# A change to a kernel

A Trainium2 kernel in Tile for eight cores. Each change is traced through the code before it is run; then its result is given, and at the end why.

## The inputs

From the reference program:

~~~python
kernel_name = 'mk_adj_resnorm_d2_adj_r2_b72ab8'
_drawn_inputs = setup_float32
def setup_float32(seed: int=0):
    np.random.seed(seed)
    _w = jnp.asarray
    def _rec_inputs():
        import jax
        import jax.numpy as jnp
        _gk = jax.random.key(0)
        x = -0.0002928 + 1 * jax.random.normal(jax.random.fold_in(_gk, 1), (128, 128, 256), jnp.float32)
        _a = jax.random.bernoulli(jax.random.fold_in(_gk, 2), 0.0625, (128, 128, 128))
        _a = jnp.logical_or(_a, jnp.swapaxes(_a, -1, -2))
        _a = jnp.logical_or(_a, jnp.eye(128, dtype=bool))
        _af = _a.astype(jnp.float32)
        _af = _af * jax.random.uniform(jax.random.fold_in(_gk, 3), (128, 128, 128), jnp.float32, 0.05, 1)
        adj = _af
        return (x, adj)
    x, adj = _rec_inputs()
    def _L0_gnn_setup():
        import jax, jax.numpy as jnp
        import numpy as np
        B, N, DIN, DOUT, K = (4, 1024, 256, 256, 3)
        key = jax.random.key(0)
        ks = jax.random.split(key, 8)
        X = jax.random.normal(ks[0], (B, N, DIN), dtype=jnp.float32)
        A = jax.random.uniform(ks[1], (B, N, N), dtype=jnp.float32)
        Wv = jax.random.normal(ks[2], (DIN, DOUT), dtype=jnp.float32) * 0.02
        bv = jax.random.normal(ks[3], (DOUT,), dtype=jnp.float32) * 0.02
        aw = jax.random.normal(ks[4], (2 * DOUT, 1), dtype=jnp.float32) * 0.05
        ab = jax.random.normal(ks[5], (1,), dtype=jnp.float32) * 0.05
        Wk = jax.random.normal(ks[6], (K, DIN, DOUT), dtype=jnp.float32) * 0.02
        bk = jax.random.normal(ks[7], (K, DOUT), dtype=jnp.float32) * 0.02
        return {'X': X, 'A': A, 'Wv': Wv, 'bv': bv, 'aw': aw, 'ab': ab, 'Wk': Wk, 'bk': bk}
    _L0_gnn_all = _L0_gnn_setup()
    _L0_gnn_in = {k: v for k, v in _L0_gnn_all.items() if k in ('Wv', 'bv', 'aw', 'ab', 'Wk', 'bk')}
    del _L0_gnn_all
    def _L1_gnn_setup():
        import jax, jax.numpy as jnp
        import numpy as np
        EPS = 1e-06
        key = jax.random.key(0)
        k1, k2, k3 = jax.random.split(key, 3)
        B, N, F, O = (8, 2048, 256, 256)
        x = jax.random.normal(k1, (B, N, F), dtype=jnp.float32)
        adj = jax.random.uniform(k2, (B, N, N), dtype=jnp.float32)
        W = jax.random.normal(k3, (O, 2 * F), dtype=jnp.float32) * (1.0 / np.sqrt(2 * F))
        return {'x': x, 'adj': adj, 'W': W}
    _L1_gnn_all = _L1_gnn_setup()
    _L1_gnn_in = {k: v for k, v in _L1_gnn_all.items() if k in ('W',)}
    del _L1_gnn_all
    return {'x': x, 'adj': adj, 'L0_gnn_Wv': _L0_gnn_in['Wv'], 'L0_gnn_bv': _L0_gnn_in['bv'], 'L0_gnn_aw': _L0_gnn_in['aw'], 'L0_gnn_ab': _L0_gnn_in['ab'], 'L0_gnn_Wk': _L0_gnn_in['Wk'], 'L0_gnn_bk': _L0_gnn_in['bk'], 'L1_gnn_W': _L1_gnn_in['W']}
def setup_float32(seed=0):
    import zlib
    import numpy as np
    out = dict(_drawn_inputs(seed))
    spreads = {}
    factors = {'L0_gnn_Wv': 4.412, 'L0_gnn_bv': 23.531, 'L0_gnn_aw': 4.499}
    for name, (base, spread) in spreads.items():
        noise = np.random.default_rng([zlib.crc32(name.encode()), seed]).standard_normal(out[name].shape)
        drawn = base * np.exp(spread * noise) if base else spread * noise
        out[name] = jnp.asarray(drawn.astype(out[name].dtype))
    for name, factor in factors.items():
        out[name] = (out[name] * factor).astype(out[name].dtype)
    return out
def setup_inputs():
    return {k: jnp.asarray(v).astype(jnp.bfloat16) for k, v in setup_float32(0).items()}
~~~

## The kernel

This version passes the check below.

~~~python
import concourse.bass as bass
from concourse import mybir
from concourse.libnrt import (
    PhysicalAddress,
    get_dma_mask_from_physical,
    logical_to_physical_core_id,
)
AF = mybir.ActivationFunctionType
OP = mybir.AluOpType
BF = mybir.dt.bfloat16
FP = mybir.dt.float32
ENG = mybir.EngineType
NB = 16
NP = NB // 2
NG = NB // 4
D = 256
N = 128
ORDER = """
w.0 w.1 w.2 w.3 w.4 w.5 w.6 w.7 w.8 w.9 w.10 w.11 w.12 xp.0 vt w.13 xc.0 vc w.14 v xp.1 vb dg.0 xc.1 tz.0.2 dd.0
te.0.2 ha.0 da.0 da.1 bb p2.0 bc qa.0 p2c.0 tm.0.2 p2.3 ta.0.2 p2.2 ts.0.2 tz.8.4 tl.0.2 ti.0.2 p2.4 te.8.4
tn.0.2 qa.5 p2c.4 qb.0 p2c.2 tz.4.4 tm.8.4 xb.2 qc.0 ta.8.4 xb.0 ts.8.4 hb.0 te.4.4 tl.8.4 p2.5 r.0 ti.8.4 ha.4
p2c.5 ra.0 tn.8.4 qa.4 tm.4.4 qb.5 ta.4.4 qb.4 rs.0 qc.5 dg.1 ha.5 dd.1 rr.0 tz.2.2 xb.4 qc.4 y0.0 ts.4.4 hb.5
te.2.2 hb.4 y1.0 xb.5 r.5 a0.0 a1.0 ac0.0 tz.12.4 r.4 ac1.0 ra.5 ra.4 p2c.3 tl.4.4 qa.2 tm.2.2 te.12.4 rs.5
ti.4.4 ta.2.2 o0.0 tn.4.4 o1.0 da.2 rr.5 rs.4 qb.2 z.0 ha.2 y0.5 qc.2 ts.2.2 za.0 qa.3 tm.12.4 rr.4 y1.5 a0.5
tl.2.2 hb.2 y0.4 ta.12.4 ac0.5 a1.5 qb.3 r.2 ac1.5 a0.4 o0.5 zs.0 qc.3 ra.2 ti.2.2 o1.5 tn.2.2 zr.0 ha.3 y1.4
ac0.4 rs.2 n1.0 hb.3 n0.0 a1.4 rr.2 z.5 ts.12.4 p2.1 r.3 sd.0 y0.2 o0.4 ac1.4 ra.3 zs.5 p2c.1 a0.2 o1.4 ac0.2
y1.2 zr.5 qa.1 tl.12.4 z.4 rs.3 qb.1 n1.5 o0.2 za.4 rr.3 n0.5 a1.2 qc.1 zs.4 ha.1 ac1.2 sd.5 y0.3 hb.1 zr.4 o1.2
r.1 n1.4 p2.6 n0.4 z.2 y1.3 sd.4 ti.12.4 ra.1 p2c.6 a0.3 za.2 tn.12.4 a1.3 ac0.3 qa.6 rs.1 ac1.3 qb.6 o0.3 zs.2
rr.1 o1.3 qc.6 y0.1 ha.6 zr.2 z.3 n1.2 hb.6 y1.1 a0.1 n0.2 a1.1 r.6 ac0.1 p2.7 sd.2 ac1.1 zs.3 o0.1 da.3 p2c.7
o1.1 rs.6 zr.3 qa.7 z.1 n1.3 rr.6 qb.7 ha.7 n0.3 qc.7 y0.6 sd.3 zs.1 hb.7 a0.6 r.7 zr.1 ac0.6 y1.6 n1.1 rs.7
o0.6 n0.1 rr.7 a1.6 z0.6 sd.1 ac1.6 y0.7 zs0.6 o1.6 a0.7 y1.7 zr0.6 z1.6 a1.7 ac0.7 n0.6 zs1.6 sd0.6 o0.7 zr1.6
z0.7 ac1.7 n1.6 zs0.7 sd1.6 o1.7 zr0.7 z1.7 n0.7 zs1.7 sd0.7 zr1.7 n1.7 sd1.7
""".split()
ALPHA_ON_DVE = {0, 8}
SPLIT = {6, 7}
RES_ON_POOL = {0, 1, 2, 3, 5}
Z_BY_ACT = {0, 2, 4}
R_BY_ACT = {1, 3}
BIAS_BY_MAX = {0, 2, 4, 5}
XB_ON_DVE = {0}
RA_ON_DVE = {1, 5}
ZA_ON_DVE = {4}
P2_ON_DVE = {4}
Q_ON_DVE = set()
AD_ON_DVE = {0}
RR_BY_ACT = set()
ZR_BY_ACT = {10}
XT_ON_DVE = set()
YA_ON_DVE = set()
def input_shard_spec():
    b = ("core_a", "core_b", "hbm")
    return {"x": (b, None, None), "adj": (b, None, None)}
def kernel(tc, ins, outs):
    nc = tc.nc
    x, adj, out = ins["x"], ins["adj"], outs[0]
    Wv, bv, aw, ab = ins["L0_gnn_Wv"], ins["L0_gnn_bv"], ins["L0_gnn_aw"], ins["L0_gnn_ab"]
    Wk, bk, W1 = ins["L0_gnn_Wk"], ins["L0_gnn_bk"], ins["L1_gnn_W"]
    with (
        tc.sbuf_pool(name="const", bufs=1) as cp,
        tc.sbuf_pool(name="work", bufs=6) as wp,
        tc.psum_pool(name="pt", bufs=2) as pt,
        tc.psum_pool(name="pm", bufs=6) as pm,
    ):
        chunks = [c for p in range(NP) for c in ([(p, 0, 1), (p, 1, 1)] if p in SPLIT else [(p, 0, 2)])]
        stage = {c: cp.tile([N, 8, c[2], D], BF, name=f"stage{c[0]}{c[1]}") for c in chunks}
        res = {c: cp.tile([N, c[2], D], BF, name=f"res{c[0]}{c[1]}") for c in chunks}
        xT = cp.tile([N, 2, NB * N], BF, name="xT")
        xn = cp.tile([N, NB, D], BF, name="xn")
        ajT = cp.tile([N, NB, N], BF, name="ajT")
        adT = cp.tile([N, NB + 1, N], BF, name="adT")
        wk = cp.tile([N, 3, 2, D], BF, name="wk")
        wvT = cp.tile([N, 2, D], BF, name="wvT")
        w1T = cp.tile([N, 4, D], BF, name="w1T")
        bks = cp.tile([N, D], BF, name="bks")
        rows = cp.tile([6, N], BF, name="rows")
        abb = cp.tile([N, 1], BF, name="abb")
        ones = cp.tile([N, N], BF, name="ones")
        tT = cp.tile([N, NB, N], BF, name="tT")
        eps5 = cp.tile([N, 1], FP, name="eps5")
        mhalf = cp.tile([N, 2], FP, name="mhalf")
        xflat = x.rearrange("b n d -> (b n) d")
        aflat = adj.rearrange("b i j -> (b i) j")
        xr = x.rearrange("b n d -> n b d")
        nc.vector.memset(ones[:], 1.0)
        nc.vector.memset(bks[:], 0.0)
        nc.vector.memset(eps5[:], 1e-5)
        nc.vector.memset(mhalf[:], -0.5)
        def ld_xT(q, b0, nb):
            rs = slice(b0 * N, (b0 + nb) * N)
            q.dma_start_transpose(out=xT[:, :, rs], in_=xflat[rs, :])
        def ld_aT(b0, nb):
            nc.sync.dma_start_transpose(out=ajT[:, b0:b0 + nb, :], in_=aflat[b0 * N:(b0 + nb) * N, :])
        nc.scalar.dma_start(out=xn[:, 0:2, :], in_=xr[:, 0:2, :])
        nc.sync.dma_start_transpose(out=wvT[:], in_=Wv[:, :])
        nc.gpsimd.dma_start(out=rows[0:4, :], in_=aw.rearrange("(k o) u -> k (o u)", k=4))
        nc.gpsimd.dma_start(out=rows[4:6, :], in_=bv.rearrange("(k o) -> k o", k=2))
        nc.scalar.dma_start(out=xn[:, 2:4, :], in_=xr[:, 2:4, :])
        wkr = Wk.rearrange("k (c p) o -> p k c o", p=N)
        nc.scalar.preload_act_table_set("natural_log_exp_and_others")
        nc.scalar.dma_start(out=wk[:, 1:3, :, :], in_=wkr[:, 1:3, :, :])
        nc.scalar.dma_start(out=wk[:, 0:1, :, :], in_=wkr[:, 0:1, :, :])
        nc.gpsimd.dma_start(out=abb[:], in_=ab[:].partition_broadcast(N))
        nc.gpsimd.dma_start(out=bks[0:3, :], in_=bk[:, :])
        ld_aT(0, 8)
        ld_xT(nc.sync, 4, 4)
        ld_xT(nc.sync, 8, 4)
        ld_xT(nc.sync, 12, 4)
        ld_aT(8, 8)
        nc.sync.dma_start(out=xn[:, 4:8, :], in_=xr[:, 4:8, :])
        nc.sync.dma_start_transpose(out=w1T[:], in_=W1[:, :])
        nc.sync.dma_start(out=xn[:, 8:16, :], in_=xr[:, 8:16, :])
        idt = adT[:, 0, :]
        nc.gpsimd.affine_select(
            out=idt, in_=ones[:], pattern=[[-1, N]], compare_op=OP.is_equal, fill=0.0, base=0, channel_multiplier=1
        )
        cols = cp.tile([N, 6], BF, name="cols")
        vb = cp.tile([N, 4], BF, name="vb")
        bsum = cp.tile([N, D], BF, name="bsum")
        nbsum = cp.tile([N, D], BF, name="nbsum")
        cst = cp.tile([N, 1], FP, name="cst")
        cst2 = cp.tile([N, 1], FP, name="cst2")
        deg = cp.tile([N, NB], FP, name="deg")
        rdeg = cp.tile([N, NB, 1], FP, name="rdeg")
        epsd = cp.tile([N, NB], FP, name="epsd")
        T = {}
        def f_w(k):
            if k == 0:
                T["w"] = pm.tile([N, D], FP, name="wps", tag="pm")
            nc.tensor.matmul(T["w"][:], lhsT=ones[:], rhs=ones[:, 0:1].broadcast_to([N, D]), start=True, stop=True)
        def f_xp(k):
            T["xp", k] = pm.tile([N, 2, 2 * N], BF, name="xps", tag="pm")
            for c in range(2):
                for u in range(2):
                    nc.tensor.transpose(
                        T["xp", k][:, c, u * N:(u + 1) * N], xn[:, 2 * k + u, c * N:(c + 1) * N], idt
                    )
        def f_xc(k):
            dst = xT[:, :, 2 * k * N:(2 * k + 2) * N]
            (nc.vector.tensor_copy if k in XT_ON_DVE else nc.scalar.copy)(dst, T["xp", k][:])
        def f_vt():
            T["rows"] = pt.tile([N, 6], BF, name="rowps", tag="pt")
            nc.tensor.transpose(T["rows"][:], rows[:], idt[0:6, 0:6])
        def f_vc():
            nc.vector.tensor_copy(cols[:], T["rows"][:])
        def f_v():
            T["v"] = pt.tile([N, 5], FP, name="vps", tag="pt")
            for k in range(2):
                for c in range(2):
                    for h in range(2):
                        nc.tensor.matmul(
                            T["v"][:, 2 * k + c:2 * k + c + 1], lhsT=wvT[:, h, c * N:(c + 1) * N],
                            rhs=cols[:, 2 * k + h:2 * k + h + 1], start=(h == 0), stop=(h == 1),
                        )
            for i in range(4):
                nc.tensor.matmul(
                    T["v"][:, 4:5], lhsT=cols[:, 4 + i % 2:5 + i % 2].broadcast_to([N, N]), rhs=cols[:, i:i + 1],
                    start=(i == 0), stop=(i == 3),
                )
        def f_vb():
            nc.vector.tensor_copy(vb[:], T["v"][:, 0:4])
            nc.vector.tensor_tensor(out=cst[:], in0=T["v"][:, 4:5], in1=abb[:], op=OP.add)
            nc.vector.tensor_scalar(out=cst2[:], in0=cst[:], scalar1=0.2, scalar2=None, op0=OP.mult)
        def vrep(k, c):
            return vb[:, 2 * k + c:2 * k + c + 1].broadcast_to([N, N])
        def f_tz(b0, nb):
            z = T["z", b0] = pt.tile([N, nb, N], FP, name="zps", tag="pt")
            for c in range(2):
                nc.tensor.matmul(z[:], lhsT=vrep(1, c), rhs=xT[:, c, b0 * N:(b0 + nb) * N], start=(c == 0), stop=False)
            for b in range(nb):
                for c in range(2):
                    nc.tensor.matmul(z[:, b, :], lhsT=xT[:, c, (b0 + b) * N:(b0 + b + 1) * N], rhs=vrep(0, c),
                                     start=False, stop=(b == nb - 1 and c == 1))
        def f_te(b0, nb):
            T["e2", b0] = wp.tile([N, nb, N], BF, name="e2")
            nc.scalar.activation(T["e2", b0][:], T["z", b0][:], AF.Exp, bias=cst2[:], scale=0.2)
            T["e1", b0] = wp.tile([N, nb, N], BF, name="e1")
            nc.scalar.activation(T["e1", b0][:], T["z", b0][:], AF.Exp, bias=cst[:])
        def f_tm(b0, nb):
            T["e", b0] = wp.tile([N, nb, N], BF, name="e")
            nc.vector.tensor_tensor(out=T["e", b0][:], in0=T["e1", b0][:], in1=T["e2", b0][:], op=OP.max)
        def f_ta(b0, nb):
            T["al", b0] = wp.tile([N, nb, N], BF, name="al")
            eng = nc.vector if b0 in ALPHA_ON_DVE else nc.gpsimd
            eng.tensor_tensor(out=T["al", b0][:], in0=T["e", b0][:], in1=ajT[:, b0:b0 + nb, :], op=OP.mult)
        def f_ts(b0, nb):
            T["rs", b0] = pt.tile([N, nb], FP, name="sps", tag="pt")
            for b in range(nb):
                nc.tensor.matmul(
                    T["rs", b0][:, b:b + 1], lhsT=T["al", b0][:, b, :], rhs=ones[:, 0:1], start=True, stop=True
                )
        def f_tl(b0, nb):
            rs = wp.tile([N, nb], FP, name="rs")
            nc.vector.tensor_scalar(out=rs[:], in0=T["rs", b0][:], scalar1=1e-12, scalar2=None, op0=OP.add)
            T["rc", b0] = wp.tile([N, nb], BF, name="rc")
            with nc.allow_low_precision("the transition matrix is kept in bf16"):
                nc.vector.reciprocal(out=T["rc", b0][:], in_=rs[:])
        def f_ti(b0, nb):
            T["ri", b0] = pt.tile([N, nb, N], FP, name="rps", tag="pt")
            for b in range(nb):
                nc.tensor.matmul(
                    T["ri", b0][:, b, :], lhsT=T["rc", b0][:, b:b + 1].broadcast_to([N, N]), rhs=idt,
                    start=True, stop=True,
                )
        def f_tn(b0, nb):
            nc.vector.tensor_tensor(out=tT[:, b0:b0 + nb, :], in0=T["al", b0][:], in1=T["ri", b0][:], op=OP.mult)
        def f_dg(h):
            T["d", h] = pt.tile([N, NB // 2], FP, name="dps", tag="pt")
            for b in range(NB // 2):
                nc.tensor.matmul(
                    T["d", h][:, b:b + 1], lhsT=ajT[:, NB // 2 * h + b, :], rhs=ones[:, 0:1], start=True, stop=True
                )
        def f_dd(h):
            hs = slice(NB // 2 * h, NB // 2 * (h + 1))
            nc.vector.tensor_scalar(out=deg[:, hs], in0=T["d", h][:], scalar1=1e-6, scalar2=None, op0=OP.max)
            nc.vector.reciprocal(out=rdeg[:, hs, 0], in_=deg[:, hs])
            nc.vector.scalar_tensor_tensor(
                out=epsd[:, hs], in0=deg[:, hs], scalar=1e-5, in1=deg[:, hs], op0=OP.mult, op1=OP.mult
            )
        def f_da(g):
            gs = slice(4 * g, 4 * g + 4)
            (nc.vector if g in AD_ON_DVE else nc.gpsimd).tensor_tensor(
                out=adT[:, 4 * g + 1:4 * g + 5, :], in0=ajT[:, gs, :],
                in1=rdeg[:, gs, :].broadcast_to([N, 4, N]), op=OP.mult,
            )
        def f_bb():
            T["bb"] = pt.tile([N, D], FP, name="bps", tag="pt")
            nc.tensor.matmul(T["bb"][:], lhsT=ones[:], rhs=bks[:], start=True, stop=True)
        def f_bc():
            nc.vector.tensor_copy(bsum[:], T["bb"][:])
            nc.vector.tensor_scalar(out=nbsum[:], in0=bsum[:], scalar1=-1.0, scalar2=None, op0=OP.mult)
        def f_xb(p):
            t = T["xb", p] = wp.tile([N, 2, D], BF, name="xb", bufs=8)
            eng = nc.vector if p in XB_ON_DVE else nc.gpsimd
            eng.tensor_tensor(out=t[:], in0=xn[:, 2 * p:2 * p + 2, :], in1=bsum[:, None, :].broadcast_to([N, 2, D]), op=OP.add)
        def xw(ps, p, k, started):
            for u in range(2):
                b = 2 * p + u
                for c in range(2):
                    nc.tensor.matmul(ps[:, u, :], lhsT=xT[:, c, b * N:(b + 1) * N], rhs=wk[:, k, c, :],
                                     start=not started, stop=False)
                    started = True
        def tx(ps, p, src):
            for u in range(2):
                nc.tensor.matmul(ps[:, u, :], lhsT=tT[:, 2 * p + u, :], rhs=src[:, u, :], start=False, stop=(u == 1))
        def f_p2(p):
            ps = T["p2", p] = pm.tile([N, 2, D], FP, name="p2ps", tag="pm")
            for u in range(2):
                b = 2 * p + u
                for c in range(2):
                    nc.tensor.matmul(ps[:, u, :], lhsT=xT[:, c, b * N:(b + 1) * N], rhs=wk[:, 2, c, :],
                                     start=(c == 0), stop=(c == 1))
        def f_p2c(p):
            t = wp.tile([N, 2, D], BF, name="p2", bufs=8)
            (nc.vector.tensor_copy if p in P2_ON_DVE else nc.scalar.copy)(t[:], T["p2", p][:])
            T["p2", p] = t
        def f_qa(p):
            T["q", p] = pm.tile([N, 2, D], FP, name="qps", tag="pm")
            xw(T["q", p], p, 1, False)
        def f_qb(p):
            tx(T["q", p], p, T["p2", p])
        def f_qc(p):
            t = wp.tile([N, 2, D], BF, name="q")
            (nc.vector.tensor_copy if p in Q_ON_DVE else nc.scalar.copy)(t[:], T["q", p][:])
            T["q", p] = t
        def f_ha(p):
            T["h", p] = pm.tile([N, 2, D], FP, name="hps", tag="pm")
            by_max = p in BIAS_BY_MAX
            if not by_max:
                nc.tensor.matmul(
                    T["h", p][:], lhsT=ones[:], rhs=bks[:, None, :].broadcast_to([N, 2, D]), start=True, stop=False
                )
            xw(T["h", p], p, 0, not by_max)
        def f_hb(p):
            tx(T["h", p], p, T["q", p])
        def relu_add(key, src, other, n, pool):
            t = T[key] = wp.tile([N, n, D], BF, name=key[0])
            if pool:
                T["relu", key] = wp.tile([N, n, D], BF, name="relu")
                nc.scalar.activation(T["relu", key][:], src, AF.Relu)
            else:
                nc.vector.scalar_tensor_tensor(out=t[:], in0=src, scalar=0.0, in1=other, op0=OP.max, op1=OP.add)
        def f_r(p):
            if p in BIAS_BY_MAX:
                T["r", p] = wp.tile([N, 2, D], BF, name="r")
                T["relu", ("r", p)] = wp.tile([N, 2, D], BF, name="relu")
                nc.vector.tensor_tensor(
                    out=T["relu", ("r", p)][:], in0=T["h", p][:], in1=nbsum[:, None, :].broadcast_to([N, 2, D]), op=OP.max
                )
            else:
                relu_add(("r", p), T["h", p][:], xn[:, 2 * p:2 * p + 2, :], 2, p in R_BY_ACT)
        def f_ra(p):
            eng = nc.vector if p in RA_ON_DVE else nc.gpsimd
            other = T["xb", p][:] if p in BIAS_BY_MAX else xn[:, 2 * p:2 * p + 2, :]
            eng.tensor_tensor(out=T["r", p][:], in0=T["relu", ("r", p)][:], in1=other, op=OP.add)
        def stats(src, n):
            st = wp.tile([N, 2, 3], FP, name="st")
            nc.vector.bn_stats(
                out=st[:].rearrange("p u s -> p (u s)"), in_=src.rearrange("p u d -> p d u") if n == 2 else src[:, 0, :]
            )
            if n == 2:
                return st, 1.0 / D
            m = wp.tile([N, 1, 3], FP, name="mv")
            nc.vector.bn_aggr(out=m[:, 0, 1:3], in_=st[:].rearrange("p u s -> p (u s)"))
            return m, 1.0
        def apply(eng, dst, src, m, rstd, u):
            eng.tensor_scalar(
                out=dst[:, u, :], in0=src[:, u, :], scalar1=m[:, u, 1:2], scalar2=rstd[:, u:u + 1],
                op0=OP.subtract, op1=OP.mult,
            )
        def f_rs(p):
            m, scale = T["rm", p], T["rv", p] = stats(T["r", p][:], 2)
            if p in RR_BY_ACT:
                T["rr", p] = wp.tile([N, 2], FP, name="rr")
                nc.vector.tensor_scalar(
                    out=T["rr", p][:], in0=m[:, :, 2], scalar1=scale, scalar2=1e-5, op0=OP.mult, op1=OP.add
                )
        def f_rr(p):
            if p in RR_BY_ACT:
                nc.gpsimd.tensor_tensor(out=T["rr", p][:], in0=T["rr", p][:], in1=mhalf[:], op=OP.pow)
                return
            t = T["rr", p] = wp.tile([N, 2], FP, name="rr")
            nc.scalar.activation(t[:], T["rm", p][:, :, 2], AF.Ln, bias=eps5[:], scale=T["rv", p])
            nc.scalar.activation(t[:], t[:], AF.Exp, scale=-0.5)
        def f_y0(p):
            t = T["rr", p]
            nc.vector.tensor_tensor(out=t[:], in0=t[:], in1=deg[:, 2 * p:2 * p + 2], op=OP.mult)
            T["y", p] = wp.tile([N, 2, D], BF, name="y")
            apply(nc.vector, T["y", p], T["r", p], T["rm", p], t, 0)
        def f_y1(p):
            apply(nc.vector, T["y", p], T["r", p], T["rm", p], T["rr", p], 1)
        def f_a(u, p):
            b = 2 * p + u
            ps = T["a", p, u] = pm.tile([N, 2, 2, N], FP, name="yps", tag="pm")
            for c in range(2):
                nc.tensor.matmul(ps[:, c, :, :], lhsT=T["y", p][:, u, c * N:(c + 1) * N],
                                 rhs=adT[:, 0:b + 2:b + 1, :], start=True, stop=True)
        def f_ac(u, p):
            t = wp.tile([N, 2, 2, N], BF, name="ya", bufs=8)
            (nc.vector.tensor_copy if 2 * p + u in YA_ON_DVE else nc.scalar.copy)(t[:], T["a", p, u][:])
            T["a", p, u] = t
        def f_o(u, p):
            if p in SPLIT:
                ps = T["o", p, u] = pm.tile([N, 1, D], FP, name="ops", tag="pm")
                dst = ps[:, 0, :]
            else:
                if u == 0:
                    T["o", p] = pm.tile([N, 2, D], FP, name="ops", tag="pm")
                dst = T["o", p][:, u, :]
            for i in range(4):
                nc.tensor.matmul(dst, lhsT=T["a", p, u][:, i % 2, i // 2, :], rhs=w1T[:, i, :],
                                 start=(i == 0), stop=(i == 3))
        def f_z(u, p):
            key, n, u0 = ("z", p, u), (2 if u is None else 1), (u or 0)
            src = T["o", p] if u is None else T["o", p, u]
            relu_add(key, src[:], T["y", p][:, u0:u0 + n, :], n, p in Z_BY_ACT)
        def f_za(u, p):
            key = ("z", p, u)
            (nc.vector if p in ZA_ON_DVE else nc.gpsimd).tensor_tensor(out=T[key][:], in0=T["relu", key][:], in1=T["y", p][:], op=OP.add)
        def f_zs(u, p):
            n, b = (2 if u is None else 1), 2 * p + (u or 0)
            m, scale = stats(T["z", p, u][:], n)
            T["zm", p, u] = m
            T["zr", p, u] = wp.tile([N, n], FP, name="zr")
            nc.vector.scalar_tensor_tensor(
                out=T["zr", p, u][:], in0=m[:, 0:n, 2], scalar=scale, in1=epsd[:, b:b + n], op0=OP.mult, op1=OP.add
            )
        def f_zr(u, p):
            t = T["zr", p, u]
            if 2 * p + (u or 0) in ZR_BY_ACT:
                nc.gpsimd.tensor_tensor(out=t[:], in0=t[:], in1=mhalf[:, 0:(2 if u is None else 1)], op=OP.pow)
                return
            nc.scalar.activation(t[:], t[:], AF.Ln)
            nc.scalar.activation(t[:], t[:], AF.Exp, scale=-0.5)
        def f_n(u, p):
            if p in SPLIT:
                apply(nc.vector, res[p, u, 1], T["z", p, u], T["zm", p, u], T["zr", p, u], 0)
            else:
                eng = nc.gpsimd if u == 1 and p in RES_ON_POOL else nc.vector
                apply(eng, res[p, 0, 2], T["z", p, None], T["zm", p, None], T["zr", p, None], u)
        ov = out.rearrange("(r b) n d -> n r b d", r=8)
        sent = []
        def f_sd(u, p):
            c = (p, u or 0, 2 if u is None else 1)
            b, n, sem = 2 * p + c[1], c[2], cc.sems[len(sent)]
            for arm in tc.SwitchCoreId([ENG.Pool, ENG.SP], n=256):
                rank = arm.logical % 8
                if rank == 0:
                    if not sent:
                        cc.wait_entry_barrier(synchronizes=[res[c][:]])
                    cc.wait_inc(sem, 3 * 16 + 4 * 8, acquire=[stage[c][:]])
                    nc.sync.dma_start(out=ov[:, 0, b:b + n, :], in_=res[c][:])
                    for i in range(n):
                        nc.sync.dma_start(out=ov[:, 1:8, b + i, :], in_=stage[c][:, 1:8, i, :])
                else:
                    dst = PhysicalAddress.from_phys(
                        logical_to_physical_core_id(arm.logical - rank, arm.node_id_4, trn_type="TRN2")
                    )
                    mask = get_dma_mask_from_physical(arm.pa.phys, dst.phys)
                    cc.remote_dma(
                        stage[c][:, rank, :, :].rearrange("p b d -> p (b d)"),
                        res[c][:].rearrange("p b d -> p (b d)"),
                        remote_sem=sem, pid=dst.pnc, routing_id=dst.rid, dma_engine_mask=mask,
                    )
            sent.append(c)
        pieces = {k[2:]: f for k, f in locals().items() if k.startswith("f_")}
        def emit(piece):
            name, *args = piece.split(".")
            args = [int(a) for a in args]
            base = name.rstrip("01")
            if base in ("a", "ac", "o", "n") or (base in ("z", "zs", "zr", "sd") and base != name):
                args = [int(name[-1])] + args
                name = base
            elif name in ("z", "za", "zs", "zr", "sd"):
                args = [None] + args
            pieces[name](*args)
        first_send = next(i for i, piece in enumerate(ORDER) if piece.startswith("sd"))
        opened = max(i for i, piece in enumerate(ORDER[:first_send]) if piece.startswith("da.")) + 1
        with tc.manual_schedule(engines={ENG.PE, ENG.Activation, ENG.DVE, ENG.Pool}):
            for piece in ORDER[:opened]:
                emit(piece)
            with tc.collective(
                replica_groups=[list(range(8))], shared_outs=[stage[c][:] for c in chunks], sems=len(chunks)
            ) as cc:
                for piece in ORDER[opened:]:
                    emit(piece)
~~~

## The check

Each version is built for the chip and then run in the instruction-level simulator with its race detector on. The run must end, and the outputs must be finite and agree with the reference within bounds. A version can fail by a data race, a semaphore race, a deadlock, NaN or inf, wrong values, a read of memory that it has not written, or a refusal by the build. The simulator fills memory that was never written with NaN and refuses most reads of bytes that still belong to an earlier tile. Tile gives a tile its slot at its first write; tiles of one tag take their slots in the order in which the code first writes them, while other ready work may be reordered; a deadlock over slots is found when the kernel is built.

## Change 1, to the kernel above

~~~diff
--- before.py
+++ after.py
@@ -379,6 +379,7 @@
                 apply(eng, res[p, 0, 2], T["z", p, None], T["zm", p, None], T["zr", p, None], u)
         ov = out.rearrange("(r b) n d -> n r b d", r=8)
         sent = []
+        counts = {}
         def f_sd(u, p):
             c = (p, u or 0, 2 if u is None else 1)
             b, n, sem = 2 * p + c[1], c[2], cc.sems[len(sent)]
@@ -396,11 +397,17 @@
                         logical_to_physical_core_id(arm.logical - rank, arm.node_id_4, trn_type="TRN2")
                     )
                     mask = get_dma_mask_from_physical(arm.pa.phys, dst.phys)
+                    counts[rank] = counts.get(rank, 0) + bin(mask).count("1")
                     cc.remote_dma(
                         stage[c][:, rank, :, :].rearrange("p b d -> p (b d)"),
                         res[c][:].rearrange("p b d -> p (b d)"),
                         remote_sem=sem, pid=dst.pnc, routing_id=dst.rid, dma_engine_mask=mask,
+                        local_sem=cc.sems[-1],
                     )
+                    if len(sent) == len(chunks) - 1:
+                        cc.wait_inc(
+                            cc.sems[-1], counts[rank], acquire_for_writing=[res[k][:] for k in chunks], block_collective=True
+                        )
             sent.append(c)
         pieces = {k[2:]: f for k, f in locals().items() if k.startswith("f_")}
         def emit(piece):
@@ -419,7 +426,7 @@
             for piece in ORDER[:opened]:
                 emit(piece)
             with tc.collective(
-                replica_groups=[list(range(8))], shared_outs=[stage[c][:] for c in chunks], sems=len(chunks)
+                replica_groups=[list(range(8))], shared_outs=[stage[c][:] for c in chunks], sems=len(chunks) + 1
             ) as cc:
                 for piece in ORDER[opened:]:
                     emit(piece)
~~~

### Trace

1. The diff, hunk by hunk.
 - Hunk 1 adds `counts = {}` beside `sent = []`: one Python dict for the whole build.
 - Hunk 2, in `f_sd`, non-zero-rank arm: `counts[rank]` grows by the set bits of `mask`. `cc.remote_dma` gains `local_sem=cc.sems[-1]`. On the last send there is a `cc.wait_inc` on that semaphore, with `acquire_for_writing` over every `res` tile and `block_collective=True`.
 - Hunk 3 asks for `sems=len(chunks) + 1`.
 - No tile, tag, bank or shape changes.

2. Number of sends and semaphore indices. `NP = 8` and `SPLIT = {6, 7}`, so `chunks` holds 6 + 2*2 = 10 entries. `ORDER` has sd.0, sd.5, sd.4, sd.2, sd.3, sd.1, sd0.6, sd1.6, sd0.7, sd1.7: ten sends. `sem = cc.sems[len(sent)]` uses indices 0 to 9. With 11 semaphores, `cc.sems[-1]` is index 10. Does it collide with a data semaphore? No, since `len(sent)` is at most 9. A core's index 10 is raised only as the local side of its own sends; the remote side stays on `sem`.

3. When does the new wait run? `sent.append(c)` follows the arm loop, so during sd1.7 `len(sent)` is 9, and `len(chunks) - 1` is 9. The condition holds only in the tenth send. Its position is after that send's `cc.remote_dma`, so all ten of the core's sends precede it in program order. A wait placed before its own producer is ruled out.

4. What does one send add to a semaphore? The receiver's unchanged line is `cc.wait_inc(sem, 3 * 16 + 4 * 8, ...)`: 80 from seven senders, of which three give 16 and four give 8. This fits one increment per engine set in `dma_engine_mask`, which is the unit `bin(mask).count("1")` counts. The Trainium skill's DMA page says that each participating engine posts a strongly ordered +1. The body of `remote_dma` is not printed, so the local unit is taken to be the same. A core whose mask has m bits therefore collects 10*m on index 10 over the run, with m = 8 or 16.

5. What value does the wait ask for? The question is whether `counts[rank]` holds one core's sends or those of several. The loop is `for arm in tc.SwitchCoreId([ENG.Pool, ENG.SP], n=256)`, and the body is Python traced once per arm. `rank = arm.logical % 8` folds the logical ids onto eight ranks, and `arm.logical - rank` finds each group's own rank 0. Both lines have a use only if `logical` goes beyond 7. With 256 arms, each rank is met 256 / 8 = 32 times in one call of `f_sd`.

6. By hand, for rank 1 with m = 16 on all its arms:
 - First send, `len(sent) = 0`: arm 1 makes `counts[1]` 16, arm 9 makes it 32, and the last such arm, 249, makes it 512.
 - Middle, after five sends: 5 * 512 = 2560.
 - Last send, starting after nine: 9 * 512 = 4608. Arm 1 adds 16 and emits a wait for 4624. Arm 9 emits 4640, and arm 249 emits 5120.

 At run time a core takes a single arm and issues ten sends, so its semaphore receives 160. The smallest wait, 4624, cannot be met. With m = 8 the pair is 2312 against 80. The dict is never cleared and is keyed by `rank` alone, so no line brings the count back to one core.

7. Could another increment fill the gap? Peers raise `remote_sem=sem`, indices 0 to 9, on rank 0. Nothing else raises index 10. Ranks 1 to 7 all stop at this wait, and `block_collective=True` ties the collective to it.

8. Remaining places. Rank 0 sends nothing and has no new wait; its ten receives still get 80 each, since the sends are issued before the stuck wait. Does `acquire_for_writing` conflict with anything? The `res` tiles are last written by `f_n`, and no later piece writes them. The eleventh semaphore is small against the 256 on the core, of which some are reserved. How `SwitchCoreId` produces its arms is not printed; if it traced only eight, the counts would be exact (160 or 80).

9. Weighing. The fault in step 6 is certain on every schedule if the arms are traced as the loop reads. It shows as a wait for more increments than the sends supply: a hang of ranks 1 to 7, or the same unreachable wait found earlier. No data race or wrong value comes before it. The forecast is a deadlock, with the unseen arm generator as the main doubt.

Verdict before the run: it deadlocks (chance of passing: 17 in 100).

### Result

The version deadlocked.

~~~text
concourse.bass_interp.DeadlockException: Deadlock detected!
 Core 4 deadlocked waiting for Sem97 (barrier_Pool_Activation_PE_DVE_SP_release), sem=0 is_ge 1 in instruction I-18934
 Core 4 deadlocked waiting for Sem97 (barrier_Pool_Activation_PE_DVE_SP_release), sem=0 is_ge 1 in instruction I-18932
~~~

## Trying a fix

Steps 5 and 6 found this fault. Core 4 is a sending core; its Sem97 release, still 0 in I-18934 and I-18932, is likely held behind the unreachable Pool wait. The repair must count one arm's sends: `len(sent) + 1` times its mask's bits, without the shared dict.

~~~diff
--- before.py
+++ after.py
@@ -380,5 +380,4 @@
         ov = out.rearrange("(r b) n d -> n r b d", r=8)
         sent = []
-        counts = {}
         def f_sd(u, p):
             c = (p, u or 0, 2 if u is None else 1)
@@ -398,5 +397,4 @@
                     )
                     mask = get_dma_mask_from_physical(arm.pa.phys, dst.phys)
-                    counts[rank] = counts.get(rank, 0) + bin(mask).count("1")
                     cc.remote_dma(
                         stage[c][:, rank, :, :].rearrange("p b d -> p (b d)"),
@@ -407,5 +405,6 @@
                     if len(sent) == len(chunks) - 1:
                         cc.wait_inc(
-                            cc.sems[-1], counts[rank], acquire_for_writing=[res[k][:] for k in chunks], block_collective=True
+                            cc.sems[-1], (len(sent) + 1) * bin(mask).count("1"),
+                            acquire_for_writing=[res[k][:] for k in chunks], block_collective=True
                         )
             sent.append(c)
~~~

In the tenth send `len(sent) + 1` is 10, and the mask is the same in every send of an arm, so the wait asks for 160 or 80, however many arms are traced. The remaining risk is the unit of `local_sem`: if a send adds something other than one per engine in the mask, the wait still hangs or leaves increments uncounted. Arms with different totals are padded at the join, so rank 0 is likely safe. Chance of passing: 80 in 100.

The patched version passed the check.

The run confirms that the count was the fault: only its value changed, and the version passed, though it was not run on a chip. The patch cures it. The Pool wait, its `acquire_for_writing` list and the eleventh semaphore stay, so nothing of the change is given up. The pass supports one local increment per mask bit, which the forecast doubted. It does not show how many arms are traced, nor that Sem97 was held behind Pool's wait, which the cause marked as likely.

## Why change 1 failed

The deciding rule is that the arms of `tc.SwitchCoreId` are traced in one Python run while a core executes only one of them, so a total kept across arms is no core's total. It comes from the code. `block_collective=True` makes Pool execute the wait. Before the change no Python total crossed arms, and the code wrote no wait on the senders' own sends. On a chip (not run) the same unreachable count would hang Pool.

The trace in hindsight. Steps 5 and 6 decided it, and their arithmetic recounts.

Step 7, "Nothing else raises index 10", is false, as is step 2's "raised only as the local side of its own sends": the join of the arms pads smaller totals up to the largest. That comes after the Pool wait inside the arm, so it does not release it.

Step 4 guessed the local unit; the patched version's pass supports one increment per mask bit. Step 8's doubt, whether only eight arms are traced, is settled by the two runs: eight would have given exact counts, and the version with exact counts passed. The exact number of arms stays unshown.

To carry over. When a wait's count is accumulated in Python across the arms of a core switch, check whether the key is unique to one arm, and compare the total with what a single core's own sends can add.
